# A change to a kernel

A Trainium2 kernel in Tile for eight cores. Each change is traced through the code before it is run; then its result is given, and at the end why.

## The inputs

From the reference program:

~~~python
kernel_name = 'mk_adaln_d1_jaxref_r8_0be8da'
~~~

The reference program's inputs, by name, type and shape, before any split over the cores:

~~~text
L0_attn_x: bfloat16 [8, 512, 128]
L0_attn_pre_norm_w: bfloat16 [128]
L0_attn_conv_w: bfloat16 [128, 1, 4]
L0_attn_conv_b: bfloat16 [128]
L0_attn_w_a: bfloat16 [128, 128]
L0_attn_w_i: bfloat16 [128, 128]
L0_attn_w_v: bfloat16 [128, 128]
L0_attn_out_proj_w: bfloat16 [128, 128]
L0_attn_decay_bias: bfloat16 [128]
L0_attn_ffn_norm_w: bfloat16 [128]
L0_attn_w_gate_up: bfloat16 [1024, 128]
L0_attn_w_down: bfloat16 [128, 512]
L0_ffn_gamma: bfloat16 [128]
L0_ffn_beta: bfloat16 [128]
L0_ffn_Wr: bfloat16 [128, 8]
L0_ffn_br: bfloat16 [8]
L0_ffn_W1: bfloat16 [8, 128, 512]
L0_ffn_b1: bfloat16 [8, 512]
L0_ffn_W2: bfloat16 [8, 512, 128]
L0_ffn_b2: bfloat16 [8, 128]
L0_c: bfloat16 [8, 128]
L0_wmod: bfloat16 [128, 768]
~~~

## The kernel

This version passes the check below.

~~~python
from contextlib import ExitStack
from concourse import mybir
from concourse.masks import make_identity
F32 = mybir.dt.float32
BF = mybir.dt.bfloat16
ALU = mybir.AluOpType
ACT = mybir.ActivationFunctionType
AX = mybir.AxisListType
ET = mybir.EngineType
ALL = ("core_a", "core_b", "hbm")
LNEXP = "natural_log_exp_and_others"
def input_shard_spec():
    return {"L0_attn_x": (ALL, None, None), "L0_c": (ALL, None)}
def kernel(tc, ins, outs):
    nc = tc.nc
    pe, act, dve, pool, sp = nc.tensor, nc.scalar, nc.vector, nc.gpsimd, nc.sync
    out = outs[0]
    g = lambda k: ins[k][(slice(None),) * len(ins[k].shape)]
    with ExitStack() as es:
        sb = es.enter_context(tc.sbuf_pool(name="sb", bufs=1))
        ps = es.enter_context(tc.psum_pool(name="ps", bufs=1))
        def S(shape, dt, name):
            return sb.tile(shape, dt, name=name)
        def bank(tag, bufs, shape=(128, 512), dt=F32):
            return ps.tile(list(shape), dt, name=tag, tag=tag, bufs=bufs)
        W = lambda: bank("w", 4)
        TR = lambda: bank("tr", 1, (128, 512), BF)
        HV = lambda t_, h: t_[:, 256 * h:256 * h + 256]
        es.enter_context(tc.manual_schedule(engines={ET.PE, ET.Activation, ET.DVE, ET.Pool, ET.SP}))
        def load(t_, src):
            sp.dma_start(out=t_, in_=src)
        def col(k):
            t_ = S([128, 1], BF, "c_" + k)
            src = g(k)
            load(t_[:], src.rearrange("a d -> d a") if len(src.shape) == 2 else src.rearrange("(d a) -> d a", a=1))
            return t_
        x_sb = S([128, 2, 2, 128], BF, "x_sb")
        xv = g("L0_attn_x")[0].rearrange("(h p j) d -> p h j d", p=128, j=2)
        load(x_sb[:, 0], xv[:, 0])
        cT = col("L0_c")
        load(x_sb[:, 1], xv[:, 1])
        wmod = S([128, 768], BF, "wmod")
        load(wmod[:, 0:256], g("L0_wmod")[:, 0:256])
        wq = S([128, 3, 128], BF, "wq")
        for i, k in enumerate(["L0_attn_w_v", "L0_attn_w_a", "L0_attn_w_i"]):
            load(wq[:, i, :], g(k))
        load(wmod[:, 256:768], g("L0_wmod")[:, 256:768])
        cw = S([128, 4], BF, "cw")
        load(cw[:], g("L0_attn_conv_w").rearrange("d a k -> d (a k)"))
        pnw = col("L0_attn_pre_norm_w")
        cvb = col("L0_attn_conv_b")
        dcb = col("L0_attn_decay_bias")
        wo = S([128, 128], BF, "wo")
        load(wo[:], g("L0_attn_out_proj_w"))
        wgu = S([128, 2, 4, 128], BF, "wgu")
        load(wgu[:], g("L0_attn_w_gate_up").rearrange("(h p c) d -> p h c d", h=2, c=4))
        fnw = col("L0_attn_ffn_norm_w")
        wd = S([128, 128, 4], BF, "wd")
        load(wd[:], g("L0_attn_w_down").rearrange("d (p c) -> d p c", c=4))
        w1 = S([128, 8, 128, 4], BF, "w1")
        w2 = S([128, 8, 4, 128], BF, "w2")
        b1 = S([128, 8, 4], BF, "b1")
        load(w2[:, 0:4], g("L0_ffn_W2")[0:4].rearrange("e (p c) h -> p e c h", c=4))
        load(b1[:], g("L0_ffn_b1").rearrange("e (p c) -> p e c", c=4))
        load(w2[:, 4:8], g("L0_ffn_W2")[4:8].rearrange("e (p c) h -> p e c h", c=4))
        b2 = S([8, 128], BF, "b2")
        load(b2[:], g("L0_ffn_b2"))
        load(w1[:, 0:4], g("L0_ffn_W1")[0:4].rearrange("e d (p c) -> d e p c", c=4))
        gam = col("L0_ffn_gamma")
        bet = col("L0_ffn_beta")
        wr = S([128, 8], BF, "wr")
        load(wr[:], g("L0_ffn_Wr"))
        br = S([1, 8], BF, "br")
        load(br[:], g("L0_ffn_br").rearrange("(a e) -> a e", a=1))
        load(w1[:, 4:8], g("L0_ffn_W1")[4:8].rearrange("e d (p c) -> d e p c", c=4))
        act.preload_act_table_set(LNEXP)
        om = S([128, 128], BF, "om")
        dve.memset(om[:], 1.0 / 128)
        junk = S([128, 512], BF, "junk")
        dve.memset(junk[:], 0.0)
        ident = S([128, 128], BF, "ident")
        make_identity(nc, ident[:])
        identf = S([128, 128], F32, "identf")
        pool.tensor_copy(identf[:], ident[:])
        eln = S([128, 1], F32, "eln")
        dve.memset(eln[:], 1e-5)
        erm = S([128, 1], F32, "erm")
        dve.memset(erm[:], 1e-6)
        hnT = S([128, 515], BF, "hnT")
        dve.memset(hnT[:, 0:3], 0.0)
        ones1 = S([1, 128], BF, "ones1")
        dve.memset(ones1[:], 1.0)
        ones8 = S([8, 8], F32, "ones8")
        dve.memset(ones8[:], 1.0)
        onesc = S([128, 256], F32, "onesc")
        pool.memset(onesc[:], 1.0)
        RBf = S([128, 8 * 33], BF, "RBf")
        pool.memset(RBf[:], 0.0)
        RB = RBf[:, 0:256].rearrange("p (e c q) -> p e c q", e=8, c=4)
        def warm(n, cols=256):
            t_ = bank("jk", 1)
            for _ in range(n):
                pe.matmul(t_[:, 0:cols], om[:], junk[:, 0:cols], start=True, stop=True)
        warm(12)
        xs = lambda h, j: x_sb[:, h, j, :]
        mv = S([128, 2, 2, 2], F32, "mv")
        st = S([128, 2, 2, 6], F32, "st")
        lnv = S([128, 2, 2], F32, "lnv")
        rs = S([128, 2, 2], F32, "rs")
        z = S([128, 2, 2, 128], F32, "z")
        ce_ = S([128, 1], F32, "ce_")
        sc_ = S([128, 1], BF, "sc_")
        mod = S([128, 6], F32, "mod")
        sa, ca, ga, sb_, cb, gb = [mod[:, i:i + 1] for i in range(6)]
        def stats(h):
            for j in range(2):
                dve.bn_stats(st[:, h, j, :], xs(h, j))
            for j in range(2):
                dve.bn_aggr(mv[:, h, j, :], st[:, h, j, :])
        def rstd(h):
            act.activation(lnv[:, h], mv[:, h, :, 1], ACT.Ln, bias=eln[:])
            act.activation(rs[:, h], lnv[:, h], ACT.Exp, scale=-0.5)
        hT = S([128, 512], F32, "hT")
        hb = S([128, 512], BF, "hb")
        sq = S([128, 512], BF, "sq")
        lnr = S([128, 512], F32, "lnr")
        R = S([128, 512], F32, "R")
        tj = lambda ap: ap.rearrange("d (p j) -> d j p", j=2)
        zps = [None, None]
        def znorm(h):
            for j in range(2):
                dve.tensor_scalar(z[:, h, j], xs(h, j), mv[:, h, j, 0:1], rs[:, h, j:j + 1], op0=ALU.subtract, op1=ALU.mult)
        def ztr(h):
            zps[h] = W()
            for j in range(2):
                pe.transpose(zps[h][:, j * 128:(j + 1) * 128], z[:, h, j], identf[:])
        def hmod(h):
            dve.tensor_scalar(tj(HV(hT, h)), zps[h][:, 0:256].rearrange("d (j p) -> d j p", j=2), ca, sa, op0=ALU.mult, op1=ALU.add)
        def rms(h, src, dst, eps, lnt, Rt):
            mp_ = W()
            pe.matmul(mp_[:, 0:256], om[:], HV(dst, h), start=True, stop=True)
            act.activation(HV(lnt, h), mp_[:, 0:256], ACT.Ln, bias=eps[:])
            act.activation(HV(Rt, h), HV(lnt, h), ACT.Exp, scale=-0.5)
        stats(0)
        act.activation(ce_[:], cT[:], ACT.Exp, scale=-1.0)
        rstd(0)
        dve.tensor_scalar(ce_[:], ce_[:], 1.0, None, op0=ALU.add)
        dve.bn_stats(st[:, 1, 0, :], xs(1, 0))
        dve.reciprocal(ce_[:], ce_[:])
        dve.bn_stats(st[:, 1, 1, :], xs(1, 1))
        dve.tensor_tensor(sc_[:], ce_[:], cT[:], op=ALU.mult)
        for j in range(2):
            dve.bn_aggr(mv[:, 1, j, :], st[:, 1, j, :])
        rstd(1)
        mp = W()
        mpb = bank("xo", 2)
        def modcol(i, o):
            one = i in (1, 4)
            pe.matmul(o, wmod[:, 128 * i:128 * i + 128], sc_[:], start=True, stop=not one)
            if one:
                pe.matmul(o, ones1[:], ones1[:, 0:1], start=False, stop=True)
        for i in range(2):
            modcol(i, mp[:, i:i + 1])
        znorm(0)
        warm(2)
        ztr(0)
        dve.tensor_copy(mod[:, 0:2], mp[:, 0:2])
        znorm(1)
        wqp = TR()
        for j in range(3):
            pe.transpose(wqp[:, j * 128:(j + 1) * 128], wq[:, j, :], ident[:])
        ztr(1)
        hmod(0)
        hmod(1)
        for i in range(2, 6):
            modcol(i, mpb[:, i:i + 1])
        warm(5)
        wqT = S([128, 3, 128], BF, "wqT")
        act.copy(wqT[:].rearrange("p a b -> p (a b)"), wqp[:, 0:384])
        act.activation(HV(sq, 0), HV(hT, 0), ACT.Square)
        act.activation(HV(sq, 1), HV(hT, 1), ACT.Square)
        mp_ = [W(), W()]
        for h in range(2):
            pe.matmul(mp_[h][:, 0:256], om[:], HV(sq, h), start=True, stop=True)
            warm(2)
        act.activation(HV(lnr, 0), mp_[0][:, 0:256], ACT.Ln, bias=erm[:])
        act.activation(HV(lnr, 1), mp_[1][:, 0:256], ACT.Ln, bias=erm[:])
        act.activation(HV(R, 0), HV(lnr, 0), ACT.Exp, scale=-0.5)
        act.activation(HV(R, 1), HV(lnr, 1), ACT.Exp, scale=-0.5)
        act.preload_act_table_set("sigmoid_and_others")
        scw = S([128, 4], F32, "scw")
        dve.tensor_tensor(scw[:], cw[:], pnw[:].to_broadcast([128, 4]), op=ALU.mult)
        wk = S([128, 4, 3, 128], BF, "wk")
        def taps(k):
            dve.tensor_scalar(wk[:, k].rearrange("p a b -> p (a b)"), wqT[:].rearrange("p a b -> p (a b)"), scw[:, k:k + 1], None, op0=ALU.mult)
        dve.tensor_copy(mod[:, 2:6], mpb[:, 2:6])
        for k in range(4):
            taps(k)
        woT = S([128, 3, 128], BF, "woT")
        wot0 = bank("tr", 1)
        pe.matmul(wot0[:, 0:128], wo[:], ident[:], start=True, stop=True)
        dve.tensor_copy(woT[:, 0], wot0[:, 0:128])
        bias = S([128, 3], F32, "bias")
        bp = W()
        for j in range(3):
            pe.matmul(bp[:, j:j + 1], wqT[:, j, :], cvb[:], start=True, stop=True)
        warm(3)
        for h in range(2):
            dve.tensor_tensor(hnT[:, 3 + 256 * h:259 + 256 * h], HV(hT, h), HV(R, h), op=ALU.mult)
        Cm = S([128, 128], BF, "Cm")
        pool.tensor_tensor(Cm[:], ident[:], om[:], op=ALU.subtract)
        for h in range(2):
            pool.tensor_copy(HV(hb, h), HV(hT, h))
        sgn = S([128, 2], F32, "sgn")
        m2 = mod[:, 2:6:3]
        pool.tensor_scalar(sgn[:], m2, 0.0, 2.0, op0=ALU.is_ge, op1=ALU.mult)
        pool.tensor_scalar(sgn[:], sgn[:], -1.0, None, op0=ALU.add)
        pool.tensor_tensor(m2, m2, sgn[:], op=ALU.mult)
        pool.tensor_scalar(m2, m2, 0.25, None, op0=ALU.max)
        pool.tensor_tensor(m2, m2, sgn[:], op=ALU.mult)
        gbc = S([128, 2, 128], BF, "gbc")
        gs = S([128, 2], F32, "gs")
        pool.tensor_copy(gs[:, 0:1], gb)
        pool.tensor_tensor(gs[:, 1:2], gb, sb_, op=ALU.mult)
        gc = S([128, 1], F32, "gc")
        pool.tensor_tensor(gc[:], gb, cb, op=ALU.mult)
        sbc = S([128, 1], BF, "sbc")
        pool.tensor_copy(sbc[:], sb_)
        fnwf = S([128, 1], F32, "fnwf")
        pool.tensor_copy(fnwf[:], fnw[:])
        gbe = S([128, 2], F32, "gbe")
        b1f = S([128, 8, 4], F32, "b1f")
        dga = S([128, 128], BF, "dga")
        dgaC = S([128, 128], BF, "dgaC")
        dve.tensor_copy(bias[:], bp[:, 0:3])
        dve.tensor_tensor(bias[:, 1:2], bias[:, 1:2], dcb[:], op=ALU.add)
        dve.tensor_scalar(dga[:], ident[:], ga, None, op0=ALU.mult)
        dve.tensor_scalar(dgaC[:], Cm[:], ga, None, op0=ALU.mult)
        dve.tensor_copy(gbc[:], gs[:].unsqueeze(2).to_broadcast([128, 2, 128]))
        a = S([128, 512], F32, "a")
        ig = S([128, 512], F32, "ig")
        vb = S([128, 512], F32, "vb")
        iv = S([128, 512], F32, "iv")
        a2 = S([128, 512], F32, "a2")
        def gate(h, j, q):
            for k in range(4):
                pe.matmul(q[:, 0:256], wk[:, k, j, :], hnT[:, k + 256 * h:k + 256 * h + 256], start=(k == 0), stop=(k == 3))
            return q
        qa0 = gate(0, 1, W())
        qa1 = gate(1, 1, W())
        qi0 = gate(0, 2, W())
        qv0 = gate(0, 0, bank("tr", 1))
        qi1 = gate(1, 2, W())
        qv1 = gate(1, 0, bank("tr", 1))
        dve.tensor_scalar(HV(vb, 0), qv0[:, 0:256], bias[:, 0:1], None, op0=ALU.add)
        gp = bank("xo", 2)
        pe.matmul(gp[:, 0:128], gbc[:, 0], ident[:], start=True, stop=True)
        pe.matmul(gp[:, 128:256], gbc[:, 1], ident[:], start=True, stop=True)
        pe.matmul(gp[:, 256:257], Cm[:], sbc[:], start=True, stop=True)
        wop = bank("xo", 2)
        pe.matmul(wop[:, 0:128], wo[:], dgaC[:], start=True, stop=True)
        pe.matmul(wop[:, 128:256], wo[:], dga[:], start=True, stop=True)
        gpa = S([128, 257], BF, "gpa")
        gbb, sgb = gpa[:, 0:128], gpa[0:1, 128:256]
        csb = S([128, 1], F32, "csb")
        act.activation(HV(a, 0), qa0[:, 0:256], ACT.Sigmoid, bias=bias[:, 1:2])
        act.activation(HV(a, 1), qa1[:, 0:256], ACT.Sigmoid, bias=bias[:, 1:2])
        act.activation(HV(ig, 0), qi0[:, 0:256], ACT.Sigmoid, bias=bias[:, 2:3])
        act.activation(HV(ig, 1), qi1[:, 0:256], ACT.Sigmoid, bias=bias[:, 2:3])
        act.copy(gpa[:], gp[:, 0:257])
        act.copy(csb[:], gp[:, 256:257])
        act.copy(woT[:, 1:3].rearrange("p a b -> p (a b)"), wop[:, 0:256])
        act.preload_act_table_set("sqrt_and_others")
        ac = S([128, 512], F32, "ac")
        cd = S([128, 512], F32, "cd")
        w = S([128, 512], F32, "w_")
        s_ = S([128, 512], F32, "s_")
        rec = S([128, 512], BF, "rec")
        def decay(h):
            dve.tensor_scalar(HV(ac, h), HV(a, h), 1e-10, None, op0=ALU.max)
            for n in range(4):
                c0 = 256 * h + 64 * n
                dve.tensor_tensor_scan(cd[:, c0:c0 + 64], ac[:, c0:c0 + 64], onesc[:, 0:64], 1e10, op0=ALU.mult, op1=ALU.mult)
        for h in range(2):
            pool.tensor_tensor(HV(a2, h), HV(a, h), HV(a, h), op=ALU.mult)
        decay(0)
        dve.tensor_scalar(HV(vb, 1), qv1[:, 0:256], bias[:, 0:1], None, op0=ALU.add)
        decay(1)
        for h in range(2):
            pool.tensor_tensor(HV(iv, h), HV(vb, h), HV(ig, h), op=ALU.mult)
        wguT = S([128, 2, 4, 128], BF, "wguT")
        wdT = S([128, 4, 128], BF, "wdT")
        wdTc = S([128, 4, 128], BF, "wdTc")
        xT = S([128, 512], BF, "xT")
        wgp = [ps.tile([128, 512], BF, name="w", tag="w", bufs=4), ps.tile([128, 512], BF, name="xo", tag="xo", bufs=2)]
        wdp = bank("tr", 1)
        wdp2 = bank("xo", 2)
        for hf in range(2):
            for c in range(4):
                pe.transpose(wgp[hf][:, c * 128:(c + 1) * 128], wgu[:, hf, c, :], ident[:])
        for c in range(4):
            pe.matmul(wdp[:, c * 128:(c + 1) * 128], wd[:, :, c], dgaC[:], start=True, stop=True)
        for c in range(4):
            pe.matmul(wdp2[:, c * 128:(c + 1) * 128], wd[:, :, c], dga[:], start=True, stop=True)
        xtp = ps.tile([128, 512], BF, name="w", tag="w", bufs=4)
        for h in range(2):
            for j in range(2):
                pe.transpose(xtp[:, 256 * h + 128 * j:256 * h + 128 * j + 128], xs(h, j), ident[:])
        warm(6)
        for h in range(2):
            act.activation(HV(w, h), HV(a2, h), ACT.Sqrt, scale=-1.0, bias=1.0)
        act.preload_act_table_set(LNEXP)
        act.copy(xT[:].rearrange("d (h p j) -> d h j p", h=2, j=2), xtp[:].rearrange("d (h j p) -> d h j p", h=2, j=2))
        for h in range(2):
            if h == 0:
                for h_ in range(2):
                    dve.scalar_tensor_tensor(HV(cd, h_), HV(cd, h_), 1.0, HV(iv, h_), op0=ALU.min, op1=ALU.mult)
            dve.scalar_tensor_tensor(HV(s_, h), HV(w, h), 1e-4, HV(cd, h), op0=ALU.max, op1=ALU.mult)
            if h == 0:
                dve.tensor_tensor_scan(HV(rec, 0), HV(ac, 0), HV(s_, 0), 0.0, op0=ALU.mult, op1=ALU.add)
        dve.tensor_tensor_scan(HV(rec, 1), HV(ac, 1), HV(s_, 1), rec[:, 255:256], op0=ALU.mult, op1=ALU.add)
        pool.tensor_copy(gbe[:, 0:1], gam[:])
        pool.tensor_copy(gbe[:, 1:2], bet[:])
        pool.tensor_copy(b1f[:], b1[:])
        Mcb = S([128, 128], BF, "Mcb")
        pool.tensor_scalar(RBf[:].rearrange("p (e k) -> p e k", k=33)[:, :, 0:32:8], b1[:], 0.0, None, op0=ALU.max)
        w2g = S([128, 8, 4, 128], BF, "w2g")
        for e in range(8):
            pool.tensor_tensor(w2g[:, e], w2[:, e], gbb.unsqueeze(1).to_broadcast([128, 4, 128]), op=ALU.mult)
        sq2 = S([128, 512], BF, "sq2")
        lnr2 = S([128, 512], F32, "lnr2")
        R2 = S([128, 512], F32, "R2")
        hn2T = S([128, 512], BF, "hn2T")
        x1s, xos = [], []
        for h in range(2):
            x1 = W()
            x1s.append(x1)
            pe.matmul(x1[:, 0:256], ident[:], HV(hb, h), start=True, stop=False)
            pe.matmul(x1[:, 0:256], woT[:, 0], HV(rec, h), start=False, stop=True)
            act.activation(HV(sq2, h), x1[:, 0:256], ACT.Square)
            warm(2)
            if h == 0:
                for h_ in range(2):
                    dve.tensor_scalar(wguT[:, h_].rearrange("p a b -> p (a b)"), wgp[h_][:], fnwf[:], None, op0=ALU.mult)
            rms(h, None, sq2, erm, lnr2, R2)
            warm(4)
            dve.tensor_tensor(HV(hn2T, h), x1[:, 0:256], HV(R2, h), op=ALU.mult)
            if h == 0:
                dve.tensor_copy(wdTc[:].rearrange("p a b -> p (a b)"), wdp[:])
            else:
                dve.tensor_copy(wdT[:].rearrange("p a b -> p (a b)"), wdp2[:])
        dgc = S([128, 128], BF, "dgc")
        dve.tensor_scalar(dgc[:], ident[:], gc[:], None, op0=ALU.mult)
        dve.tensor_scalar(Mcb[:], Cm[:], cb, None, op0=ALU.mult)
        act.preload_act_table_set("silu_and_others")
        av = S([128, 4, 512], BF, "av")
        ces = [(e, c) for e in range(8) for c in range(4)]
        tk = lambda ap, h, j: tj(HV(ap, h))[:, j, :]
        xcb = S([128, 512], BF, "xcb")
        sq3 = S([128, 512], BF, "sq3")
        lnr3 = S([128, 512], F32, "lnr3")
        R3 = S([128, 512], F32, "R3")
        zb = S([128, 512], BF, "zb")
        sq4 = S([128, 512], BF, "sq4")
        lnr4 = S([128, 512], F32, "lnr4")
        R4 = S([128, 512], F32, "R4")
        xh = S([128, 512], BF, "xh")
        xnT = S([128, 512], BF, "xnT")
        hc, hd, m3, m4 = xos, [None, None], [None, None], [None, None]
        def b2_sq3(h):
            dve.tensor_copy(HV(xcb, h), hc[h][:, 0:256])
            dve.tensor_tensor(HV(sq3, h), HV(xcb, h), HV(xcb, h), op=ALU.mult)
            m3[h] = W()
            pe.matmul(m3[h][:, 0:256], om[:], HV(sq3, h), start=True, stop=True)
        def b2_ln3(h):
            act.activation(HV(lnr3, h), m3[h][:, 0:256], ACT.Ln, bias=eln[:])
        def b2_exp3(h):
            act.activation(HV(R3, h), HV(lnr3, h), ACT.Exp, scale=-0.5)
            dve.tensor_tensor(HV(zb, h), hc[h][:, 0:256], HV(R3, h), op=ALU.mult)
            hd[h] = W()
            pe.matmul(hd[h][:, 0:256], Mcb[:], HV(zb, h), start=True, stop=True)
        def b2_sq4(h):
            act.activation(HV(sq4, h), hd[h][:, 0:256], ACT.Square, bias=csb[:])
            m4[h] = W()
            pe.matmul(m4[h][:, 0:256], om[:], HV(sq4, h), start=True, stop=True)
        def b2_ln4(h):
            act.activation(HV(lnr4, h), m4[h][:, 0:256], ACT.Ln, bias=eln[:])
        def b2_exp4(h):
            act.activation(HV(R4, h), HV(lnr4, h), ACT.Exp, scale=-0.5)
            dve.scalar_tensor_tensor(HV(xh, h), hd[h][:, 0:256], csb[:], HV(R4, h), op0=ALU.add, op1=ALU.mult)
        bs = [None]
        def bs_mm(h, lhs, rhs, stop=False):
            for j in range(2):
                t = 2 * h + j
                pe.matmul(bs[0][:, t * 128:(t + 1) * 128], lhs(j), rhs(j), start=False, stop=stop)
        def xo_pre(h):
            xo = bank("xo", 2)
            xos.append(xo)
            pe.matmul(xo[:, 0:256], dgaC[:], HV(hb, h), start=True, stop=False)
            pe.matmul(xo[:, 0:256], Cm[:], HV(xT, h), start=False, stop=False)
            pe.matmul(xo[:, 0:256], woT[:, 1], HV(rec, h), start=False, stop=False)
        def glu(h, c):
            gp = W()
            pe.matmul(gp[:, 0:256], wguT[:, 0, c, :], HV(hn2T, h), start=True, stop=True)
            pe.matmul(gp[:, 256:512], wguT[:, 1, c, :], HV(hn2T, h), start=True, stop=True)
            sl = sb.tile([128, 256], F32, name="sl", tag="sl", bufs=4)
            act.activation(sl[:], gp[:, 0:256], ACT.Silu)
            dve.tensor_tensor(HV(av[:, c], h), sl[:], gp[:, 256:512], op=ALU.mult)
        glu(0, 0)
        glu(0, 1)
        xo_pre(0)
        glu(0, 2)
        glu(0, 3)
        xo_pre(1)
        for c in range(4):
            glu(1, c)
        act.preload_act_table_set(LNEXP)
        cp = bank("tr", 1)
        def cemm(n):
            for _ in range(n):
                e, c = ces.pop(0)
                pe.matmul(cp[0:8, 0:128], RB[:, e, c, :], w2g[:, e, c, :], start=(e + c == 0), stop=(e == 7 and c == 3))
        def bs_av(h, c0, c1):
            for c in range(c0, c1):
                bs_mm(h, lambda j: tk(av[:, c], h, j), lambda j: wdT[:, c, :])
        for c in range(4):
            pe.matmul(xos[0][:, 0:256], wdTc[:, c, :], HV(av[:, c], 0), start=False, stop=(c == 3))
        for c in range(4):
            pe.matmul(xos[1][:, 0:256], wdTc[:, c, :], HV(av[:, c], 1), start=False, stop=(c == 3))
        cemm(2)
        b2_sq3(0)
        cemm(4)
        b2_sq3(1)
        b2_ln3(0)
        b2_ln3(1)
        cemm(18)
        b2_exp3(0)
        b2_exp3(1)
        ce = S([8, 128], F32, "ce")
        cb2 = S([8, 128], F32, "cb2")
        dd = S([8, 128], BF, "dd")
        cemm(4)
        b2_sq4(0)
        cemm(4)
        b2_sq4(1)
        dve.tensor_copy(ce[:], cp[0:8, 0:128])
        dve.tensor_tensor(cb2[:], b2[:], gbb[0:8, :], op=ALU.mult)
        dve.tensor_tensor(cb2[:], ce[:], cb2[:], op=ALU.add)
        b2_ln4(0)
        b2_ln4(1)
        tp = bank("tr", 1)
        pe.matmul(tp[0:8, 0:128], ones8[:], cb2[:], start=True, stop=True)
        dve.tensor_tensor(dd[:], tp[0:8, 0:128], ce[:], op=ALU.subtract)
        bs[0] = bank("jk", 1)
        pe.matmul(bs[0][:], om[:], junk[:], start=True, stop=False)
        for h in range(2):
            bs_mm(h, lambda j: ident[:], lambda j: xs(h, j))
            bs_mm(h, lambda j: tk(hb, h, j), lambda j: dga[:])
            bs_mm(h, lambda j: tk(rec, h, j), lambda j: woT[:, 2])
        bs_av(0, 0, 4)
        bs_av(1, 0, 2)
        b2_exp4(0)
        b2_exp4(1)
        for h in range(2):
            dve.tensor_scalar(HV(xnT, h), HV(xh, h), gbe[:, 0:1], gbe[:, 1:2], op0=ALU.mult, op1=ALU.add)
        def bs_rest():
            bs_av(1, 2, 4)
            for h in range(2):
                bs_mm(h, lambda j: tk(zb, h, j), lambda j: dgc[:])
                bs_mm(h, lambda j: ones1[:], lambda j: sgb)
        lg = S([128, 4, 8], F32, "lg")
        t8 = S([128, 4, 8], F32, "t8")
        G = S([128, 4, 8], F32, "G")
        mk = S([128, 4, 8], F32, "mk")
        sm = S([128, 4], F32, "sm")
        GT = S([8, 512], BF, "GT")
        bc = lambda ap: ap.to_broadcast([128, 4, 8])
        lp = bank("xo", 2)
        for h in range(2):
            for j in range(2):
                t = 2 * h + j
                pe.matmul(lp[:, t * 8:t * 8 + 8], tk(xnT, h, j), wr[:], start=True, stop=False)
                pe.matmul(lp[:, t * 8:t * 8 + 8], ones1[:], br[:], start=False, stop=True)
        def router(k):
            if k == 0:
                dve.tensor_copy(lg[:].rearrange("p a b -> p (a b)"), lp[:, 0:32])
                for t in range(4):
                    dve.max(t8[:, t], lg[:, t])
            elif k == 1:
                dve.tensor_tensor(mk[:], lg[:], bc(t8[:, :, 1:2]), op=ALU.is_ge)
                dve.tensor_tensor(lg[:], lg[:], bc(t8[:, :, 0:1]), op=ALU.subtract)
            elif k == 2:
                act.activation(G[:], lg[:], ACT.Exp)
            elif k == 3:
                dve.reduce_sum(sm[:], G[:], axis=AX.X)
                dve.reciprocal(sm[:], sm[:])
                dve.tensor_tensor(G[:], G[:], mk[:], op=ALU.mult)
                dve.tensor_tensor(G[:], G[:], bc(sm[:].unsqueeze(2)), op=ALU.mult)
        h1s = {}
        osb = S([128, 4, 128], BF, "osb")
        acc = S([128, 4, 128], F32, "acc")
        def cols(hs):
            return (0, 512) if len(hs) == 2 else (256 * hs[0], 256 * hs[0] + 256)
        def up_(e, hs, on_dve=(2,), after=None):
            lo, hi = cols(hs)
            h1 = sb.tile([128, 4, 512], BF, name="h1", tag="h1", bufs=4)
            for c in range(4):
                q = W()
                pe.matmul(q[:, 0:hi - lo], w1[:, e, :, c], xnT[:, lo:hi], start=True, stop=True)
                if c in on_dve:
                    dve.tensor_scalar(h1[:, c, lo:hi], q[:, 0:hi - lo], b1f[:, e, c:c + 1], 0.0, op0=ALU.add, op1=ALU.max)
                else:
                    act.activation(h1[:, c, lo:hi], q[:, 0:hi - lo], ACT.Relu, bias=b1f[:, e, c:c + 1])
                if after is not None:
                    after(c)
            h1s[e] = h1
        def down(e, hs):
            h1 = h1s[e]
            y = bank("xo", 2)
            for h in hs:
                for j in range(2):
                    t = 2 * h + j
                    for c in range(4):
                        pe.matmul(y[:, t * 128:(t + 1) * 128], tk(h1[:, c], h, j), w2g[:, e, c, :],
                                  start=(c == 0), stop=(c == 3))
            return y
        def gating(e, hs, y):
            for h in hs:
                for j in range(2):
                    t = 2 * h + j
                    dve.scalar_tensor_tensor((osb if e == 7 else acc)[:, t], y[:, t * 128:(t + 1) * 128], G[:, t, e:e + 1],
                                             acc[:, t], op0=ALU.mult, op1=ALU.add)
        H0, H1, HB = (0,), (1,), (0, 1)
        every = S([128, 2, 8, 256], BF, "every")
        def gtr():
            gtp = bank("tr", 1)
            for t in range(4):
                pe.transpose(gtp[0:8, t * 128:(t + 1) * 128], G[:, t, :], identf[:])
            act.copy(GT[:], gtp[0:8, :])
        def base():
            for h in range(2):
                bs_mm(h, lambda j: GT[:, (2 * h + j) * 128:(2 * h + j + 1) * 128], lambda j: dd[:])
            pe.matmul(bs[0][:], ones1[:], junk[0:1, :], start=False, stop=True)
            act.copy(acc[:].rearrange("p a b -> p (a b)"), bs[0][:])
        up_(0, HB, (1, 3), lambda c: router(0) if c == 1 else router(1) if c == 3 else None)
        bs_rest()
        up_(1, HB, (1, 3), lambda c: router(2) if c == 0 else router(3) if c == 1 else None)
        y0 = down(0, HB)
        up_(2, HB, (1, 3), lambda c: gtr() if c == 0 else None)
        base()
        y1 = down(1, HB)
        gating(0, HB, y0)
        up_(3, HB)
        gating(1, HB, y1)
        for e in (2, 3):
            y = down(e, HB)
            up_(e + 2, HB)
            gating(e, HB, y)
        y = down(4, HB)
        up_(6, HB)
        gating(4, HB, y)
        for e, h in ((5, H0), (6, H0), (7, H0), (5, H1), (6, H1), (7, H1)):
            y = down(e, h)
            if (e, h) == (5, H0):
                up_(7, HB)
            gating(e, h, y)
        with tc.collective(replica_groups=[list(range(8))], shared_outs=[every[:, 0], every[:, 1]], sems=2) as cc:
            for h in range(2):
                mine = osb[:, 2 * h:2 * h + 2].rearrange("p a b -> p (a b)")
                inc = cc.remote_dma_broadcast_einops(every[:, h], mine, remote_sem=cc.sems[h], repeat="R p f -> S p R f")
                cc.wait_inc(cc.sems[h], inc, acquire=[every[:, h]])
        for h in range(2):
            for r_ in range(0, 8, 4):
                sp.dma_start(out=out[r_:r_ + 4].rearrange("b (h p j) d -> p b h j d", h=2, j=2)[:, :, h],
                             in_=every[:, h, r_:r_ + 4, :].rearrange("p b (j d) -> p b j d", j=2))
~~~

## The check

Each version is built for the chip and then run in the instruction-level simulator with its race detector on. The run must end, and the outputs must be finite and agree with the reference within bounds. A version can fail by a data race, a semaphore race, a deadlock, NaN or inf, wrong values, a read of memory that it has not written, or a refusal by the build. The simulator fills memory that was never written with NaN and refuses most reads of bytes that still belong to an earlier tile. Tile gives a tile its slot at its first write; tiles of one tag take their slots in the order in which the code first writes them, while other ready work may be reordered; a deadlock over slots is found when the kernel is built.

## Change 1, to the kernel above

~~~diff
--- before.py
+++ after.py
@@ -152,6 +152,11 @@
         for j in range(2):
             dve.bn_aggr(mv[:, 1, j, :], st[:, 1, j, :])
         rstd(1)
+        xT = S([128, 512], BF, "xT")
+        xtp = ps.tile([128, 512], BF, name="xo", tag="xo", bufs=2)
+        for h in range(2):
+            for j in range(2):
+                pe.transpose(xtp[:, 256 * h + 128 * j:256 * h + 128 * j + 128], xs(h, j), ident[:])
         mp = W()
         mpb = bank("xo", 2)
         def modcol(i, o):
@@ -176,6 +181,7 @@
             modcol(i, mpb[:, i:i + 1])
         warm(5)
         wqT = S([128, 3, 128], BF, "wqT")
+        act.copy(xT[:].rearrange("d (h p j) -> d h j p", h=2, j=2), xtp[:].rearrange("d (h j p) -> d h j p", h=2, j=2))
         act.copy(wqT[:].rearrange("p a b -> p (a b)"), wqp[:, 0:384])
         act.activation(HV(sq, 0), HV(hT, 0), ACT.Square)
         act.activation(HV(sq, 1), HV(hT, 1), ACT.Square)
@@ -239,25 +245,24 @@
         dve.tensor_copy(gbc[:], gs[:].unsqueeze(2).to_broadcast([128, 2, 128]))
         a = S([128, 512], F32, "a")
         ig = S([128, 512], F32, "ig")
-        vb = S([128, 512], F32, "vb")
         iv = S([128, 512], F32, "iv")
         a2 = S([128, 512], F32, "a2")
-        def gate(h, j, q):
+        def gate(h, j, q, c0=0):
             for k in range(4):
-                pe.matmul(q[:, 0:256], wk[:, k, j, :], hnT[:, k + 256 * h:k + 256 * h + 256], start=(k == 0), stop=(k == 3))
+                pe.matmul(q[:, c0:c0 + 256], wk[:, k, j, :], hnT[:, k + 256 * h:k + 256 * h + 256], start=(k == 0), stop=(k == 3))
             return q
         qa0 = gate(0, 1, W())
         qa1 = gate(1, 1, W())
         qi0 = gate(0, 2, W())
-        qv0 = gate(0, 0, bank("tr", 1))
         qi1 = gate(1, 2, W())
-        qv1 = gate(1, 0, bank("tr", 1))
-        dve.tensor_scalar(HV(vb, 0), qv0[:, 0:256], bias[:, 0:1], None, op0=ALU.add)
         gp = bank("xo", 2)
         pe.matmul(gp[:, 0:128], gbc[:, 0], ident[:], start=True, stop=True)
         pe.matmul(gp[:, 128:256], gbc[:, 1], ident[:], start=True, stop=True)
         pe.matmul(gp[:, 256:257], Cm[:], sbc[:], start=True, stop=True)
         wop = bank("xo", 2)
+        qv = bank("tr", 1)
+        for h in range(2):
+            gate(h, 0, qv, 256 * h)
         pe.matmul(wop[:, 0:128], wo[:], dgaC[:], start=True, stop=True)
         pe.matmul(wop[:, 128:256], wo[:], dga[:], start=True, stop=True)
         gpa = S([128, 257], BF, "gpa")
@@ -269,7 +274,6 @@
         act.activation(HV(ig, 1), qi1[:, 0:256], ACT.Sigmoid, bias=bias[:, 2:3])
         act.copy(gpa[:], gp[:, 0:257])
         act.copy(csb[:], gp[:, 256:257])
-        act.copy(woT[:, 1:3].rearrange("p a b -> p (a b)"), wop[:, 0:256])
         act.preload_act_table_set("sqrt_and_others")
         ac = S([128, 512], F32, "ac")
         cd = S([128, 512], F32, "cd")
@@ -277,47 +281,32 @@
         s_ = S([128, 512], F32, "s_")
         rec = S([128, 512], BF, "rec")
         def decay(h):
-            dve.tensor_scalar(HV(ac, h), HV(a, h), 1e-10, None, op0=ALU.max)
+            (pool if h else dve).tensor_scalar(HV(ac, h), HV(a, h), 1e-10, None, op0=ALU.max)
             for n in range(4):
                 c0 = 256 * h + 64 * n
                 dve.tensor_tensor_scan(cd[:, c0:c0 + 64], ac[:, c0:c0 + 64], onesc[:, 0:64], 1e10, op0=ALU.mult, op1=ALU.mult)
+        decay(0)
+        decay(1)
         for h in range(2):
             pool.tensor_tensor(HV(a2, h), HV(a, h), HV(a, h), op=ALU.mult)
-        decay(0)
-        dve.tensor_scalar(HV(vb, 1), qv1[:, 0:256], bias[:, 0:1], None, op0=ALU.add)
-        decay(1)
-        for h in range(2):
-            pool.tensor_tensor(HV(iv, h), HV(vb, h), HV(ig, h), op=ALU.mult)
+        dve.scalar_tensor_tensor(iv[:], qv[:], bias[:, 0:1], ig[:], op0=ALU.add, op1=ALU.mult)
         wguT = S([128, 2, 4, 128], BF, "wguT")
         wdT = S([128, 4, 128], BF, "wdT")
         wdTc = S([128, 4, 128], BF, "wdTc")
-        xT = S([128, 512], BF, "xT")
         wgp = [ps.tile([128, 512], BF, name="w", tag="w", bufs=4), ps.tile([128, 512], BF, name="xo", tag="xo", bufs=2)]
         wdp = bank("tr", 1)
-        wdp2 = bank("xo", 2)
         for hf in range(2):
             for c in range(4):
                 pe.transpose(wgp[hf][:, c * 128:(c + 1) * 128], wgu[:, hf, c, :], ident[:])
         for c in range(4):
             pe.matmul(wdp[:, c * 128:(c + 1) * 128], wd[:, :, c], dgaC[:], start=True, stop=True)
-        for c in range(4):
-            pe.matmul(wdp2[:, c * 128:(c + 1) * 128], wd[:, :, c], dga[:], start=True, stop=True)
-        xtp = ps.tile([128, 512], BF, name="w", tag="w", bufs=4)
-        for h in range(2):
-            for j in range(2):
-                pe.transpose(xtp[:, 256 * h + 128 * j:256 * h + 128 * j + 128], xs(h, j), ident[:])
-        warm(6)
         for h in range(2):
             act.activation(HV(w, h), HV(a2, h), ACT.Sqrt, scale=-1.0, bias=1.0)
         act.preload_act_table_set(LNEXP)
-        act.copy(xT[:].rearrange("d (h p j) -> d h j p", h=2, j=2), xtp[:].rearrange("d (h j p) -> d h j p", h=2, j=2))
-        for h in range(2):
-            if h == 0:
-                for h_ in range(2):
-                    dve.scalar_tensor_tensor(HV(cd, h_), HV(cd, h_), 1.0, HV(iv, h_), op0=ALU.min, op1=ALU.mult)
+        dve.scalar_tensor_tensor(cd[:], cd[:], 1.0, iv[:], op0=ALU.min, op1=ALU.mult)
+        for h in range(2):
             dve.scalar_tensor_tensor(HV(s_, h), HV(w, h), 1e-4, HV(cd, h), op0=ALU.max, op1=ALU.mult)
-            if h == 0:
-                dve.tensor_tensor_scan(HV(rec, 0), HV(ac, 0), HV(s_, 0), 0.0, op0=ALU.mult, op1=ALU.add)
+        dve.tensor_tensor_scan(HV(rec, 0), HV(ac, 0), HV(s_, 0), 0.0, op0=ALU.mult, op1=ALU.add)
         dve.tensor_tensor_scan(HV(rec, 1), HV(ac, 1), HV(s_, 1), rec[:, 255:256], op0=ALU.mult, op1=ALU.add)
         pool.tensor_copy(gbe[:, 0:1], gam[:])
         pool.tensor_copy(gbe[:, 1:2], bet[:])
@@ -338,6 +327,8 @@
             pe.matmul(x1[:, 0:256], ident[:], HV(hb, h), start=True, stop=False)
             pe.matmul(x1[:, 0:256], woT[:, 0], HV(rec, h), start=False, stop=True)
             act.activation(HV(sq2, h), x1[:, 0:256], ACT.Square)
+            if h == 0:
+                act.copy(woT[:, 1:3].rearrange("p a b -> p (a b)"), wop[:, 0:256])
             warm(2)
             if h == 0:
                 for h_ in range(2):
@@ -347,8 +338,6 @@
             dve.tensor_tensor(HV(hn2T, h), x1[:, 0:256], HV(R2, h), op=ALU.mult)
             if h == 0:
                 dve.tensor_copy(wdTc[:].rearrange("p a b -> p (a b)"), wdp[:])
-            else:
-                dve.tensor_copy(wdT[:].rearrange("p a b -> p (a b)"), wdp2[:])
         dgc = S([128, 128], BF, "dgc")
         dve.tensor_scalar(dgc[:], ident[:], gc[:], None, op0=ALU.mult)
         dve.tensor_scalar(Mcb[:], Cm[:], cb, None, op0=ALU.mult)
@@ -409,6 +398,10 @@
         glu(0, 0)
         glu(0, 1)
         xo_pre(0)
+        wdp2 = bank("tr", 1)
+        for c in range(4):
+            pe.matmul(wdp2[:, c * 128:(c + 1) * 128], wd[:, :, c], dga[:], start=True, stop=True)
+        dve.tensor_copy(wdT[:].rearrange("p a b -> p (a b)"), wdp2[:])
         glu(0, 2)
         glu(0, 3)
         xo_pre(1)
~~~

### Trace

1. The hunks, in order.
 - After `rstd(1)`: `xT` and `xtp` (bf16, tag "xo") appear, with four transposes of `xs(h, j)`.
 - Before the `wqT` copy: `act.copy(xT...)` drains `xtp`.
 - Gates: `vb` goes. `gate` gains `c0`. `qv0` and `qv1` (two "tr" tiles) become one `qv` filled in columns 0:256 and 256:512 after the `gp` matmuls. The two `vb` adds go.
 - The `woT[:, 1:3]` copy from `wop` leaves the sigmoid block.
 - Decay: `ac` of half 1 moves to Pool, and both decays precede `a2`. One DVE instruction makes `iv` from `qv`, bias and `ig`. The old `xT`/`xtp`, the early `wdp2` and `warm(6)` go. The `cd` product becomes 512 wide and the loop is reshaped.
 - In the x1 loop at `h == 0`: the `woT[:, 1:3]` copy lands after the Square. The `wdT` copy leaves.
 - After `xo_pre(0)`: `wdp2` as a "tr" tile, four matmuls and the `wdT` copy.

2. PSUM budget: tags are w 4, tr 1, jk 1, xo 2, so 8 banks. No `bufs` value changed, and the total stays 8 of 8. SBUF loses `vb` (2 KiB per partition) and gains nothing.

3. Tag "xo", in order of first write, slots A and B. `xtp` A; `mpb` B; `gp` A; `wop` B; `wgp[1]` A; `xo_pre(0)` B; `xo_pre(1)` A; `lp` B.
 Does `gp` get A? It needs the `xT` copy on ACT, which stands before `wqT` and waits only on four transposes that PE issues far earlier. `wop` needs `dve.tensor_copy(mod[:, 2:6], mpb[:, 2:6])`, which precedes the DVE work that builds `wk` and `gbc`, already needed by PE at that point. Both are free.

4. `wop` now lives until the x1 loop. Could a tile written before then need its slot? Between them only `wgp[1]` takes "xo", and it gets A once `act.copy(gpa...)` and `act.copy(csb...)` have read `gp`. Those wait on the sigmoids, whose inputs `qa0`, `qa1`, `qi0`, `qi1` PE wrote before `gp`.
 The early `wdp2`, which would have been a second taker, was removed in the same diff. The next taker, `xo_pre(0)`, comes on PE after the whole x1 loop. The copy that frees B waits on ACT behind `act.activation(HV(sq2, 0)...)`, hence on x1(0), which PE issues before `xo_pre(0)`. No cycle.

5. Does x1 itself need the moved copy? It reads `woT[:, 0]`, written by `dve.tensor_copy(woT[:, 0], wot0...)`. Slots 1 and 2 are first read by `xo_pre`, `woT[:, 1]`, and by `bs_mm`, `woT[:, 2]`, both after the copy in the code. Even if dependencies were taken over the whole tile, the copy waits for x1(0) and x1(1) waits for the copy. The order still runs forward.

6. Tag "tr", one slot: `wqp`, `wot0`, `qv`, `wdp`, `wdp2`, `cp`, then `tp` and `gtp`.
 `wot0` waits for the `wqT` copy; `qv` waits for the `woT[:, 0]` copy. `wdp` waits for the `iv` instruction on DVE. Does that instruction wait for PE work after `wdp`? In front of it on DVE stand both decays, which need `a` from ACT, `ac` half 1 from Pool, and `onesc`. It needs `ig` of both halves, from `qi0` and `qi1`. All PE producers come before `wdp`. Pool's `ac` write needs `a` only, and the Pool work before it needs `mod` and `hT`. No cycle.

7. `wdp2` waits for `wdTc`, copied by DVE at `h == 0` of the x1 loop. PE then reaches `wdp2` after `glu(0, 0)`, `glu(0, 1)` and `xo_pre(0)`. DVE reaches the `wdT` copy after the products of those two glu calls and before `glu(0, 2)`, whose matmuls follow `wdp2` on PE. Both queues run forward. `cp` then needs this copy; `cemm(2)` is much later. `wdT` is first read in `bs_av(0, 0, 4)`, after the write. `wd` and `dga` are allocated once and keep their data.

8. Tag "w": `mp`, `zps[0]`, `zps[1]`, `mp_[0]`, `mp_[1]`, `bp`, `qa0`, `qa1`, `qi0`, `qi1`, `wgp[0]`, x1(0), rms(0), x1(1), rms(1), glu tiles. The old `xtp` between `wgp[0]` and x1(0) is gone, so the slot sequence shifts by one.
 `wgp[0]` takes the slot of `qa0`, x1(0) of `qa1`, rms(0) of `qi0`, x1(1) of `qi1`: all freed by sigmoids. rms(1) takes the slot of `wgp[0]`, freed by the `wguT` copy at `h == 0`, or another free one. For the glu tiles, x1(0) is freed by `hn2T` half 0 and rms(0) once read by Ln. No later reader blocks an earlier writer.

9. `qv` holds two groups in one bank. Does the second start harm the first? `gate(0, 0, qv, 0)` runs k = 0 to 3 to its stop before `gate(1, 0, qv, 256)` begins. The Trainium skill's PSUM page says the starting matmul clears bits over the bank, not data. Group 0 has no later accumulating matmul, so columns 0:256 keep their sums. Group 1 then sets its own columns and adds on k = 1..3. The operand widths are right: for h = 1, k = 3 the moving slice is 259:515, the end of `hnT`. The 512 fp32 columns fill 2 KiB exactly.

10. `dve.scalar_tensor_tensor(iv[:], qv[:], bias[:, 0:1], ig[:], ...)`: one tensor from PSUM, one from SBUF, one fp32 pointer scalar. The same page limits VectorE to one PSUM tensor input, which is kept. All start at partition 0. The value is (qv + bias)·ig, the old `vb`·`ig`. `bias` column 0 comes from `bp` earlier on DVE. No read of `vb` is left.

11. `xT`: `x_sb` is loaded and `ident` built before the transposes. Output is bf16 from bf16, in four even, dense 128-column blocks, so the paired writes of transposes land in place. The copy pattern is unchanged. Copy is in every activation set, so the LNEXP position suits it, as does the later `woT` copy. Each reuse of slot A begins with a start or a transpose.

12. Pool's `ac` operands are SBUF fp32, and max with 1e-10 is the same arithmetic. The scans then read `ac` on DVE, a dependence Tile tracks. The 512-wide `cd` product is elementwise, with `iv` and the clamped `cd` of both halves already written. `s_` is complete for both halves before the two `rec` scans, and the second is seeded by `rec[:, 255:256]`, written just before.

13. `warm(6)` wrote only the "jk" tile, which nothing reads. Its removal alters no value; later warm calls and `bs` still take that bank in PE order.

14. No fault was met. The riskiest new access is the late read of `wop` while only two "xo" slots exist. It closes with the removal of `wdp2` from "xo", so that B is next wanted by `xo_pre(0)`, behind the x1 loop. The forecast is a pass.

Verdict before the run: it passes the check (chance of passing: 91 in 100).

### Result

The version passed the check.

## Why change 1 passed

A near version deadlocked:

~~~text
concourse.bass_interp.DeadlockException: Deadlock detected!
Tile jk_450 (needed by I-451, InstMatmult from kernel.py::103) is waiting for a slot of tag 'jk' (without tag= or offset=, a tile's tag is its name) of pool 'ps' (bufs=1); all of that tag's slots are held by jk_397.
If the tiles on a line above must be live at the same time, raise bufs= for their tag or give some of them another tag.
Core 0, ins I-452, InstMatmult from kernel.py::103 deadlocked waiting for instruction I-451, InstMatmult from kernel.py::103 to start in instruction I-452
[cut]
~~~

From that version to this one (the hunks that bear on the fault; 4 others are left out):

~~~diff
--- before.py
+++ after.py
@@ -288,8 +294,6 @@
         wdT = S([128, 4, 128], BF, "wdT")
         wdTc = S([128, 4, 128], BF, "wdTc")
-        xT = S([128, 512], BF, "xT")
         wgp = [ps.tile([128, 512], BF, name="w", tag="w", bufs=4), ps.tile([128, 512], BF, name="xo", tag="xo", bufs=2)]
         wdp = bank("tr", 1)
-        wdp2 = bank("jk", 1)
         for hf in range(2):
             for c in range(4):
@@ -297,10 +301,4 @@
         for c in range(4):
             pe.matmul(wdp[:, c * 128:(c + 1) * 128], wd[:, :, c], dgaC[:], start=True, stop=True)
-        for c in range(4):
-            pe.matmul(wdp2[:, c * 128:(c + 1) * 128], wd[:, :, c], dga[:], start=True, stop=True)
-        xtp = ps.tile([128, 512], BF, name="w", tag="w", bufs=4)
-        for h in range(2):
-            for j in range(2):
-                pe.transpose(xtp[:, 256 * h + 128 * j:256 * h + 128 * j + 128], xs(h, j), ident[:])
         for h in range(2):
             act.activation(HV(w, h), HV(a2, h), ACT.Sqrt, scale=-1.0, bias=1.0)
@@ -343,6 +339,4 @@
             if h == 0:
                 dve.tensor_copy(wdTc[:].rearrange("p a b -> p (a b)"), wdp[:])
-            else:
-                dve.tensor_copy(wdT[:].rearrange("p a b -> p (a b)"), wdp2[:])
         dgc = S([128, 128], BF, "dgc")
         dve.tensor_scalar(dgc[:], ident[:], gc[:], None, op0=ALU.mult)
~~~

The tightest place is one-slot PSUM tags. The near version gave `wdp2` tag "jk" (`wdp2 = bank("jk", 1)`) and read it only in the x1 loop, under `else`, by `dve.tensor_copy(wdT..., wdp2[:])`. But `warm` also takes "jk", and the x1 loop calls `warm(2)` and `warm(4)` at `h == 0`, before that copy. On PE's fixed order the warm matmul waits for the slot; the release waits for the copy at `h == 1`, which DVE reaches after `hn2T` half 1, whose x1 matmuls stand on PE behind the waiting warm matmul. The message says a new "jk" tile waits for a slot held by `jk_397`, and the waiting matmul, line 103, is the one in `warm`. `bank` names tiles by tag, so `jk_397` is either an earlier `warm` tile or `wdp2`. A `warm` tile has no reader and is done once PE's own earlier matmuls are, so the holder is `wdp2`.

The passing version writes `wdp2 = bank("tr", 1)` after `xo_pre(0)` and copies it at once. Its predecessor on "tr", `wdp`, is read into `wdTc` at `h == 0` of the x1 loop, and the next "tr" tile, `cp`, comes after the glu calls. So no PE instruction queued between the `wdp2` matmuls and the copy needs that slot. The message shows the slot held; Tile releases a tile's slot only after every access to that tile, the last read included.

On a chip. No chip run of this version is shown, and a pass in the simulator leaves that open.

The trace in hindsight. The forecast was right. Steps 6 and 7 decided it: "tr" is walked in order, and the `wdT` copy is placed behind two glu calls with no later "tr" writer in front of it. Steps 3 and 4 do the same for "xo".

Step 2 holds on recount: 4+1+1+2 is 8 banks, and SBUF loses `vb` (2 KiB per partition) and gains nothing. Step 12 has one slip: it calls `cd` clamped before the product, but the min with 1.0 is `op0` of that product itself, and only `ac` was clamped earlier; no value turns on it. 

Step 13 treats "jk" rightly: in this version only `warm` and `bs` use it. Step 8's "or another free one" left one slot open. The pass settles the slot doubts in steps 3 to 8.

To carry over. When a change moves a PSUM tile to a one-slot tag or moves its last read, list every later writer of that tag on the in-order PE queue, helper calls such as `warm` included, and check that none precedes what the freeing copy depends on.
